# A change to a kernel

A Trainium2 kernel in raw Bass. Each change is traced through the code before it is run; then its result is given, and at the end why.

## The inputs

From the reference program:

~~~python
kernel_name = 'mk_gnn_resnorm_d4_gnn_r32_eda0b3'
~~~

The reference program's inputs, by name, type and shape:

~~~text
x: float32 [3125, 64]
src: int32 [100000]
dst: int32 [100000]
edge_attr_16: float32 [100000, 16]
edge_attr_64: float32 [100000, 64]
edge_attr_9: float32 [100000, 9]
edge_type_64: int32 [100000]
edge_weight1: float32 [100000, 1]
L0_gnn_W_l: float32 [64, 64]
L0_gnn_b_l: float32 [64]
L0_gnn_W_r: float32 [64, 64]
L0_gnn_b_r: float32 [64]
L0_gnn_W_e: float32 [16, 64]
L0_gnn_att: float32 [4, 16]
L0_gnn_bias: float32 [64]
L0_gnn_gamma: float32 [64]
L0_gnn_beta: float32 [64]
L1_gnn_Wq: float32 [64, 128]
L1_gnn_Cqk: float32 [64, 9, 128]
L1_gnn_Cv: float32 [64, 9, 128]
L1_gnn_k_w1: float32 [64, 64]
L1_gnn_k_b1: float32 [64]
L1_gnn_k_w2: float32 [64, 128]
L1_gnn_k_b2: float32 [128]
L1_gnn_v_w1: float32 [64, 64]
L1_gnn_v_b1: float32 [64]
L1_gnn_v_w2: float32 [64, 128]
L1_gnn_v_b2: float32 [128]
L1_gnn_W_out: float32 [128, 64]
L1_gnn_W_self: float32 [64, 64]
L1_gnn_gamma: float32 [64]
L1_gnn_beta: float32 [64]
L2_gnn_Wq: float32 [64, 64]
L2_gnn_bq: float32 [64]
L2_gnn_Wk: float32 [64, 64]
L2_gnn_bk: float32 [64]
L2_gnn_Wv: float32 [64, 64]
L2_gnn_bv: float32 [64]
L2_gnn_Wo: float32 [64, 64]
L2_gnn_bo: float32 [64]
L2_gnn_Wf: float32 [64, 64]
L2_gnn_bf: float32 [64]
L2_gnn_gamma: float32 [64]
L2_gnn_beta: float32 [64]
L3_gnn_basis: float32 [64, 64, 64]
L3_gnn_comp: float32 [64, 64]
L3_gnn_bias: float32 [64]
L3_gnn_res_w: float32 [64, 64]
L3_gnn_res_b: float32 [64]
L3_gnn_gamma: float32 [64]
L3_gnn_beta: float32 [64]
~~~

## The kernel

This version passes the check below. Parts that the changes do not touch are left out, as marked.

~~~python
import concourse.bass as bass
from concourse import mybir
from contextlib import ExitStack
F32 = mybir.dt.float32
I32 = mybir.dt.int32
BF16 = mybir.dt.bfloat16
F32R = mybir.dt.float32r
ALU = mybir.AluOpType
ACT = mybir.ActivationFunctionType
AX = mybir.AxisListType
NODES, EDGES, D = 3125, 100000, 64
P = 128
# ... lines 13 to 15 left out
C = 8
J = 784
NCH = J // C
EPAD = P * J
# ... lines 20 to 22 left out
HEADS = [4, 8, 4, 4]
SUMS = [68, 136, 68, 64]
ROW = [s + h for s, h in zip(SUMS, HEADS)]
# ... lines 26 to 39 left out
def graph_kernel(nc, x, dst_shifted, src, ea16, ea64t, ea9t, etype, ew, w64, we, cfix, w2, b1, b2, wout, vecs, basis,
# ... lines 41 to 51 left out
    relidx = dram("relidx", [P, J], I32)
# ... lines 53 to 56 left out
    def unique(name):
        uses[name] = uses.get(name, 0) + 1
        return name if uses[name] == 1 else f"{name}_{uses[name]}"
    top = ExitStack()
    with top:
        def sb(name, shape, dt=F32, ctx=top):
            return ctx.enter_context(nc.sbuf_tensor(unique(name), shape, dt))
# ... lines 64 to 72 left out
        SAME = sb("SAME", [P, J])
        BREAK = sb("BREAK", [P, J])
# ... lines 75 to 82 left out
        parked = top.enter_context(nc.semaphore("parked"))
# ... lines 84 to 88 left out
        def phase_semaphore(name):
            sem = nc.alloc_semaphore(unique(name))
            open_semaphores.append(sem)
            return sem
# ... lines 93 to 98 left out
        class Steps:
            def __init__(self, eng, sem, base=0):
                self.eng, self.sem, self.base, self.n = eng, sem, base, 0
            def do(self, ins):
                ins.then_inc(self.sem, 1)
                self.n += 1
                return ins
            def wait(self, back=0):
                self.eng.wait_ge(self.sem, self.base + (self.n - back))
# ... lines 108 to 118 left out
        def wait(eng, sem, value):
            if not isinstance(value, int) or value > 0:
                eng.wait_ge(sem, value)
                if eng is nc.sync and not isinstance(value, int):
                    eng.sem_inc(parked, 1)
# ... lines 124 to 129 left out
        BLANKS = J // 56
        spread_zeroed = top.enter_context(nc.semaphore("spread_zeroed"))
        carries_nulled = top.enter_context(nc.semaphore("carries_nulled"))
        segments = dst_shifted[0:EPAD].rearrange("(q s) -> q s", s=SEG)
        with ExitStack() as ctx:
            def s(name):
                return phase_semaphore(name)
            DSTX = sb("DSTX", [P, 2, J], I32, ctx)
            NEXT = sb("NEXT", [P, 2], I32, ctx)
            TYPES = sb("TYPES", [P, 2, J], I32, ctx)
            RIDX = sb("RIDX", [P, J], I32, ctx)
# ... lines 141 to 147 left out
            FB = ctx.enter_context(nc.psum_tensor(unique("FB"), [P, 512], F32))
            PR = [ctx.enter_context(nc.psum_tensor(unique(f"PR{b}"), [P, 512], F32)) for b in range(2)]
# ... lines 150 to 156 left out
            with nc.Block() as block:
                @block.sync
                def _(sp):
                    sp.dma_start(DSTX[:, 0, :], dst_shifted[1:1 + EPAD].rearrange("(p j) -> p j", j=J))\
                      .then_inc(dst_in, 16)
                    sp.dma_start(DSTX[:, 1, :], dst_shifted[0:EPAD].rearrange("(p j) -> p j", j=J))\
                      .then_inc(dst_in, 16)
                    sp.dma_start(NEXT[:, :], dst_shifted[1 + J:1 + J + EPAD].rearrange("(p j) -> p j", j=J)[:, 0:2])\
# ... lines 165 to 213 left out
                def _(v):
# ... lines 215 to 234 left out
                    st.do(nc.vector.tensor_tensor(ST[:, 5, 0:1], DSTX[:, 0, 0:1], DSTX[:, 0, J - 1:J],
# ... lines 236 to 279 left out
        def project(weights, n_out, biases, tables, keep, spread_at=None, spread_tab=spread, width=64):
            per = 512 // n_out
            units = [(k, min(per, K - k)) for k in range(0, K, per)]
            with ExitStack() as ctx:
# ... lines 284 to 287 left out
                PT = [ctx.enter_context(nc.psum_tensor(unique(f"PT{b}"), [P, 512], F32)) for b in range(2)]
                PO = [ctx.enter_context(nc.psum_tensor(unique(f"PO{b}"), [P, 512], F32)) for b in range(4)]
# ... lines 290 to 359 left out
        def project_relations():
            with ExitStack() as ctx:
# ... lines 362 to 371 left out
                PT = [ctx.enter_context(nc.psum_tensor(unique(f"PT{b}"), [P, 512], F32)) for b in range(2)]
                PO = [ctx.enter_context(nc.psum_tensor(unique(f"PO{b}"), [P, 512], F32)) for b in range(6)]
# ... lines 374 to 418 left out
                        pe.wait_ge(rel_lo, 8)
                        for u in range(K * 8):
                            k, g = u // 8, u % 8
                            if u >= 6:
                                w = u - 6
                                pe.wait_ge(act_copied if w % 2 == 0 else dve_copied, w // 2 + 1)
                            for n, w in enumerate((whi, wlo)):
                                last = nc.tensor.matmul(PO[u % 6][:, :], XT2[:, k * P:(k + 1) * P],
                                                        w[:, g * 512:(g + 1) * 512], start=(n == 0), stop=(n == 1))
                            last.then_inc(m_done, 1)
                    @block.scalar
                    def _(act):
                        for g, (k0, m) in enumerate(GROUPS):
                            act.wait_ge(t_done, g + 1)
                            nc.scalar.activation(XT[:, k0 * P:(k0 + m) * P], PT[g % 2][0:64, 0:m * P], ACT.Copy)\
                              .then_inc(t_copied, 1)
                            nc.scalar.activation(XT2[:, k0 * P:(k0 + m) * P], PT[g % 2][:, 0:m * P], ACT.Copy)\
                              .then_inc(t_copied, 1)
                        for g in range(8):
                            act.wait_ge(rel_w, g + 1)
                            nc.scalar.activation(WHI[:, :, 8 * g:8 * g + 8], by_relation(PO[g % 4]), ACT.Copy)\
                              .then_inc(rel_hi, 1)
                        for u in range(0, K * 8, 2):
                            k, g = u // 8, u % 8
                            act.wait_ge(m_done, u + 1)
                            if k >= 2 and g == 0:
                                act.wait_ge(stored[k % 2], 16 * (k // 2))
                            nc.scalar.activation(YS[k % 2][:, g * 512:(g + 1) * 512], PO[u % 6][:, :], ACT.Copy)\
                              .then_inc(act_copied, 1)
                    @block.vector
                    def _(v):
                        for g, (k0, m) in enumerate(GROUPS):
                            v.wait_ge(t_copied, 2 * g + 2)
                            lo = XT2[64:128, k0 * P:(k0 + m) * P]
                            nc.vector.tensor_tensor(lo, PT[g % 2][64:128, 0:m * P], lo.bitcast(F32),
                                                    ALU.subtract).then_inc(t_split, 1)
                        for g in range(8):
                            v.wait_ge(rel_hi, g + 1)
                            nc.vector.tensor_tensor(WLO[:, :, 8 * g:8 * g + 8], by_relation(PO[g % 4]),
                                                    WHI[:, :, 8 * g:8 * g + 8].bitcast(F32),
                                                    ALU.subtract).then_inc(rel_lo, 1)
                        for r in range(4):
                            m = min(8 * r + 8, K) - 8 * r
                            v.wait_ge(res_done, r + 1)
                            nc.vector.tensor_tensor(
                                KEEP[:, 8 * r:8 * r + m, :], PT[r % 2][:, 0:m * 64].rearrange("p (k n) -> p k n", k=m),
                                vec("res_b").unsqueeze(1).to_broadcast([P, m, 64]), ALU.add).then_inc(res_copied, 1)
                        v.wait_ge(res_copied, 4)
                        nc.vector.tensor_scalar(KEEP[:, :, :], KEEP[:, :, :], 0.0, None, ALU.max)\
                          .then_inc(res_copied, 1)
                        for u in range(1, K * 8, 2):
                            k, g = u // 8, u % 8
                            v.wait_ge(m_done, u + 1)
                            if k >= 2 and g == 1:
                                v.wait_ge(stored[k % 2], 16 * (k // 2))
                            nc.vector.tensor_copy(YS[k % 2][:, g * 512:(g + 1) * 512], PO[u % 6][:, :])\
                              .then_inc(dve_copied, 1)
                    @block.sync
                    def _(sp):
                        for a in range(2):
                            sp.dma_start(BASIS[:, 64 * a:64 * a + 64, :], basis).then_inc(basis_in, 16)
                        for k in range(K):
                            sp.wait_ge(act_copied, 4 * k + 4)
                            sp.wait_ge(dve_copied, 4 * k + 4)
                            sp.dma_start(rel_v[k, :, :], YS[k % 2][:, :]).then_inc(stored[k % 2], 16)
                        sp.wait_ge(stored[0], 16 * ((K + 1) // 2))
                        sp.wait_ge(stored[1], 16 * (K // 2))
        def row_view(tab, t):
            return tab.rearrange("(p j) f -> p j f", j=J)[:, bass.ds(t * C, C), :]
        def before(n, b):
            return n - (1 - b)
        class Edges:
            def __init__(self, ctx, layer, tables, indices):
                self.layer, self.tables, self.indices = layer, tables, indices
                self.H, self.R = HEADS[layer], SUMS[layer]
                self.FE = self.H * CH
                self.weights = self.R > self.FE
                self.running_max = layer < 2
                self.ctx = ctx
                self.N_READY = 9 if layer == 0 else 7
# ... lines 499 to 508 stand in the diff
                self.T1 = sb("T1", [P, C, self.FE], F32, ctx)
                self.idx_in, self.attr_in, self.stored = (
                    [self.sem(f"{name}{b}") for b in range(2)] for name in ("idx_in", "attr_in", "stored"))
                self.rows_in = [[self.sem(f"rows{g}_in{b}") for b in range(2)] for g in range(len(tables))]
                self.ready, self.a_steps, self.b_steps = self.sem("ready"), self.sem("a_steps"), self.sem("b_steps")
                self.args_ready, self.exps_ready = self.sem("args_ready"), self.sem("exps_ready")
                self.decays_ready, self.scanned = self.sem("decays_ready"), self.sem("scanned")
# ... lines 516 to 523 stand in the diff
                    self.raw_turned, self.held, self.expanded = (self.sem("raw_turned"), self.sem("held"),
                                                                 self.sem("expanded"))
                    self.x_steps, self.first_in = self.sem("x_steps"), self.sem("first_in")
            def sem(self, name):
# ... lines 528 to 533 stand in the diff
                fills = [(SC[1][:, :, :], 0.0), (MS[1][:, :, :], NEG), (self.BR[:, :, :], NEG)]
                fills += [(self.DEC[b][:, :, :], 0.0) for b in range(2)]
                if self.layer == 0:
                    fills += [(self.HOLD[b][:, :, :], 0.0) for b in range(2)]
                fills += [(self.OUT[b][:, :, self.R:], 0.0) for b in range(2)]
                for ap, value in fills:
                    nc.gpsimd.memset(ap, value).then_inc(self.ready, 1)
                assert len(fills) == self.N_READY, len(fills)
            def first_rows(self, pool, table):
                pool.indirect_dma_start(out=self.FIRST[:, :], out_offset=None, in_=table,
                                        in_offset=bass.IndirectOffsetOnAxis(ap=FIRST_DST[:, 0:1], axis=0))\
                    .then_inc(self.first_in, 16)
            def load_spread(self, sp, t, n, b, first):
                if not first:
                    wait(sp, self.raw_turned, t - 1)
                sp.dma_start(self.RAW[b][:, :, :], row_view(spread, t)).then_inc(self.raw_in[b], 16)
            def turn(self, act, t, n, b, first):
                wait(act, self.raw_in[b], (n + 1) * 16)
                if not first:
                    wait(act, self.expanded, t - 1)
                nc.scalar.activation(self.XI[b][:, :, 1:1 + C], self.RAW[b][:, :, :].rearrange("p j f -> p f j"),
                                     ACT.Copy).then_inc(self.raw_turned, 1)
                if self.layer == 2:
                    self.same_factors(act, t, b, first)
                else:
                    act.sem_inc(parked, 1)
                    nc.scalar.activation(self.HOLD[b][:, :, 1:1 + C],
                                         SAME[:, bass.ds(t * C, C)].unsqueeze(1).to_broadcast([P, 64, C]),
                                         ACT.Copy).then_inc(self.held, 1)
            def expand(self, v, t, n, b, first):
                st = Steps(v, self.x_steps, t)
                if first:
                    wait(v, self.first_in, 16)
                    before_ = self.FIRST[:, :].unsqueeze(2)
                else:
                    before_ = self.XE[1 - b][:, :, C:C + 1]
                st.do(nc.vector.tensor_copy(self.XI[b][:, :, 0:1], before_))
                st.wait()
                wait(v, self.raw_turned, t + 1)
                if self.layer == 2:
                    wait(v, self.decays_ready, t + 1)
                else:
                    wait(v, self.held, t + 1)
                flat = lambda ap: ap.rearrange("p f j -> p (f j)")
                nc.vector.tensor_tensor_scan(flat(self.XE[b][:, :, :]), flat(self.HOLD[b][:, 0:64, :]),
                                             flat(self.XI[b][:, :, :]), 0.0, ALU.mult, ALU.add)\
                    .then_inc(self.expanded, 1)
                wait(v, self.expanded, t + 1)
            def gathers(self, pool):
                def step(t, n, b, first, last):
                    wait(pool, self.idx_in[b], (n + 1) * (16 * len(self.indices)))
                    if not first:
                        wait(pool, self.scanned, t - 1)
                    pool.sem_inc(parked, 1)
                    for c in range(C):
                        for g, (tab, _, which) in enumerate(self.tables):
                            pool.indirect_dma_start(
                                out=self.G[g][b][:, c, :], out_offset=None, in_=tab,
                                in_offset=bass.IndirectOffsetOnAxis(ap=self.IDX[which][b][:, c:c + 1], axis=0),
                            ).then_inc(self.rows_in[g][b], 16)
                chunks(pool, step)
            def load_indices(self, sp, t, n, b, first):
                if not first:
                    for g in range(len(self.tables)):
                        wait(sp, self.rows_in[g][b], n * (16 * C))
                for name, source in self.indices.items():
                    sp.dma_start(self.IDX[name][b][:, :], source[:, bass.ds(t * C, C)])\
                      .then_inc(self.idx_in[b], 16)
            def maxima(self, v, st, t, n, b, first):
                nc_v, H = nc.vector, self.H
                st.do(nc_v.tensor_copy(self.LG[:, :, 0:1], MS[1 - b][:, 0:H, C:C + 1]))
                st.wait()
                if not first:
                    wait(v, self.copied_out, (t - 1) * 2)
                flat = lambda ap: ap.rearrange("p h j -> p (h j)")
                st.then(nc_v.tensor_tensor_scan(flat(MS[b][:, 0:H, :]), flat(self.BR[:, :, :]),
                                                flat(self.LG[:, :, :]), 0.0, ALU.add, ALU.max))
                if not first:
                    wait(v, self.exps_ready, t)
                st.do(nc_v.tensor_tensor(self.ARG[:, 0, :, :], MS[b][:, 0:H, 0:C], MS[b][:, 0:H, 1:1 + C],
                                         ALU.subtract))
                st.then(nc_v.tensor_tensor(self.ARG[:, 1, :, :], self.LG[:, :, 1:1 + C], MS[b][:, 0:H, 1:1 + C],
                                           ALU.subtract))
                nc_v.tensor_tensor(self.ARG[:, 0, :, :], self.ARG[:, 0, :, :], self.BR[:, :, 1:1 + C], ALU.add)\
                    .then_inc(self.args_ready, 1)
            def breaks(self, st, t):
                st.do(nc.vector.tensor_scalar(self.BR[:, :, 1:1 + C],
                                              BREAK[:, bass.ds(t * C, C)].unsqueeze(1)
                                              .to_broadcast([P, self.H, C]), 1.0, None, ALU.mult))
            def sums(self, v, t, n, b, first, rows, weight=None):
                H, FE, R = self.H, self.FE, self.R
                st = Steps(v, self.b_steps, t * (3 if self.weights else 2))
                wait(v, self.decays_ready, (t + 1) * self.n_decays())
                if self.layer == 2:
                    wait(v, self.exps_ready, t + 1)
                if weight is None:
                    w = self.EX[b][:, 1, :, :].unsqueeze(2).to_broadcast([P, H, CH, C])
                    st.do(nc.vector.tensor_tensor(
                        self.MSG[:, 0:FE, 1:1 + C].rearrange("p (h c) j -> p h c j", c=CH),
                        rows.rearrange("p j (h c) -> p h c j", c=CH), w, ALU.mult))
                    st.do(nc.vector.tensor_copy(self.MSG[:, FE:R, 1:1 + C], self.EX[b][:, 1, :, :]))
                else:
                    st.do(nc.vector.tensor_tensor(self.MSG[:, :, 1:1 + C], rows.rearrange("p j f -> p f j"),
                                                  weight.unsqueeze(1).to_broadcast([P, FE, C]), ALU.mult))
                st.do(nc.vector.tensor_copy(self.MSG[:, :, 0:1], SC[1 - b][:, 0:R, C:C + 1]))
                st.wait()
                if not first:
                    wait(v, self.copied_out, (t - 1) * self.n_copies())
                flat = lambda ap: ap.rearrange("p r j -> p (r j)")
                nc.vector.tensor_tensor_scan(flat(SC[b][:, 0:R, :]), flat(self.DEC[b][:, :, :]),
                                             flat(self.MSG[:, :, :]), 0.0, ALU.mult, ALU.add)\
                    .then_inc(self.scanned, 1)
                wait(v, self.scanned, t + 1)
            def n_decays(self):
                return 2 if self.running_max else 1
            def n_copies(self):
                return 2 if self.running_max else 1
            def factors(self, act, t, n, b, first):
                H, FE, R = self.H, self.FE, self.R
                if self.layer != 3:
                    wait(act, self.args_ready, t + 1)
                if not first:
                    wait(act, self.scanned, t - 1)
                if self.running_max:
                    nc.scalar.activation(self.EX[b][:, :, :, :], self.ARG[:, :, :, :], ACT.Exp)\
                      .then_inc(self.exps_ready, 1)
                    wait(act, self.exps_ready, t + 1)
                    decay = self.EX[b][:, 0, :, :]
                    nc.scalar.activation(self.DEC[b][:, 0:FE, 1:1 + C].rearrange("p (h c) j -> p h c j", c=CH),
                                         decay.unsqueeze(2).to_broadcast([P, H, CH, C]), ACT.Copy)\
                      .then_inc(self.decays_ready, 1)
                    nc.scalar.activation(self.DEC[b][:, FE:R, 1:1 + C], decay, ACT.Copy)\
                      .then_inc(self.decays_ready, 1)
                    return
                if self.layer == 2:
                    nc.scalar.activation(self.EX[b][:, 1, :, :], self.ARG[:, 1, :, :], ACT.Exp)\
# ... lines 670 to 672 left out
            def same_factors(self, act, t, b, first):
# ... lines 674 to 676 left out
                nc.scalar.activation(self.DEC[b][:, :, 1:1 + C],
                                     SAME[:, bass.ds(t * C, C)].unsqueeze(1).to_broadcast([P, self.R, C]),
                                     ACT.Copy)\
                  .then_inc(self.decays_ready, 1)
            def store_rows(self, act, t, n, b, early):
                R, H = self.R, self.H
# ... lines 683 to 685 left out
                nc.scalar.activation(self.OUT[b][:, :, 0:R], SC[b][:, 0:R, 1:1 + C].rearrange("p r j -> p j r"),
                                     ACT.Copy).then_inc(self.copied_out, 1)
                if self.running_max:
                    nc.scalar.activation(self.OUT[b][:, :, R:R + H],
                                         MS[b][:, 0:H, 1:1 + C].rearrange("p r j -> p j r"), ACT.Copy)\
                      .then_inc(self.copied_out, 1)
                wait(act, self.copied_out, (t + 1) * self.n_copies())
                act.dma_start(row_view(scan_tabs[self.layer], t), self.OUT[b][:, :, :])\
# ... lines 694 to 697 left out
        def edges_0(src_ap):
            with ExitStack() as ctx:
                e = Edges(ctx, 0, [(xl_tab, 64, "src")], {"src": src_ap})
                ATTR = e.pair("ATTR", [P, C, 16])
                ATTR_T = sb("ATTR_T", [P, P], F32, ctx)
                WE8 = sb("WE8", [P, C, 64], F32, ctx)
                EAT = e.pair("EAT", [P, 512])
                HT = e.pair("HT", [P, 2, 512])
                WKV = e.pair("WKV", [P, C, 256])
# ... lines 707 to 713 left out
                attr_t, attr_c, projected, we_in, cleared = (e.sem("attr_t"), e.sem("attr_c"), e.sem("projected"),
                                                             e.sem("we_in"), e.sem("cleared"))
                proj_used = e.sem("proj_used")
                w_in, w2_blank, b2_steps, b2_in = e.sem("w_in"), e.sem("w2_blank"), e.sem("b2_steps"), e.sem("b2_in")
                ZQ = sb("ZQ", [P, C, 128], F32, ctx)
                zq_ready, spread_q_zeroed = e.sem("zq_ready"), e.sem("spread_q_zeroed")
                eat_in, wkv_stored = ([e.sem(f"{name}{b}") for b in range(2)] for name in ("eat_in", "wkv_stored"))
                hidden, rectified, wkv_done, wkv_out = (e.sem("hidden"), e.sem("rectified"), e.sem("wkv_done"),
                                                        e.sem("wkv_out"))
                with nc.Block() as block:
# ... lines 724 to 851 left out
                    def _(v):
# ... lines 853 to 861 left out
                        def logits(t, n, b, first):
                            T, LG = e.T1, e.LG
                            st = Steps(v, e.a_steps, t * 9)
                            wait(v, e.rows_in[0][b], (n + 1) * (16 * C))
                            st.then(nc.vector.tensor_tensor(T[:, :, :], e.G[0][b][:, :, :],
                                                            e.XE[b][:, :, 1:1 + C].rearrange("p f j -> p j f"),
                                                            ALU.add))
                            wait(v, projected, t + 1)
                            nc.vector.tensor_tensor(T[:, :, :], T[:, :, :],
                                                    PROJ[:, :].rearrange("p (j f) -> p j f", j=C),
                                                    ALU.add).then_inc(proj_used, 1)
                            wait(v, proj_used, t + 1)
                            st.then(nc.vector.scalar_tensor_tensor(out=T[:, :, :], in0=T[:, :, :], scalar=0.2,
                                                                   in1=T[:, :, :], op0=ALU.mult, op1=ALU.max))
                            st.then(nc.vector.tensor_tensor(T[:, :, :], T[:, :, :],
                                                            vec("att").unsqueeze(1).to_broadcast([P, C, 64]),
                                                            ALU.mult))
                            if not first:
                                wait(v, e.args_ready, t)
                            e.breaks(st, t)
                            st.do(nc.vector.tensor_reduce(LG[:, :, 1:1 + C].rearrange("p h j -> p j h"),
                                                          T[:, :, :].rearrange("p j (h c) -> p j h c", c=CH),
                                                          AX.X, ALU.add))
                            e.maxima(v, st, t, n, b, first)
                            assert st.n == 9, st.n
                        def step(t, n, b, first, last):
                            e.expand(v, t, n, b, first)
                            logits(t, n, b, first)
                            e.sums(v, t, n, b, first, e.G[0][b][:, :, :])
                        chunks(v, step)
        def edges_2(src_ap):
            with ExitStack() as ctx:
                e = Edges(ctx, 2, [(kv_tab, 128, "src")], {"src": src_ap})
                with nc.Block() as block:
                    @block.sync
                    def _(sp):
                        def step(t, n, b, first, last):
                            e.load_indices(sp, t, n, b, first)
                            e.load_spread(sp, t, n, b, first)
                        chunks(sp, step)
                    @block.gpsimd
                    def _(pool):
                        e.constants()
                        e.first_rows(pool, q2_tab)
                        e.gathers(pool)
                    @block.scalar
                    def _(act):
                        wait(act, e.ready, e.N_READY)
                        def step(t, n, b, first, last):
                            if first:
                                e.turn(act, t, n, b, True)
                            e.factors(act, t, n, b, first)
                            if not last:
                                e.turn(act, t + 1, n + b, 1 - b, False)
                            e.store_rows(act, t, n, b, first)
                        chunks(act, step)
                        e.drain_stores(act)
                    @block.vector
                    def _(v):
                        wait(v, e.ready, e.N_READY)
                        def scores(t, n, b, first):
                            st = Steps(v, e.a_steps, t * 3)
                            wait(v, e.rows_in[0][b], (n + 1) * (16 * C))
                            st.then(nc.vector.tensor_tensor(e.T1[:, :, :], e.G[0][b][:, :, 0:64],
                                                            e.XE[b][:, :, 1:1 + C].rearrange("p f j -> p j f"),
                                                            ALU.mult))
                            st.then(nc.vector.tensor_reduce(e.LG[:, :, 0:C].rearrange("p h j -> p j h"),
                                                            e.T1[:, :, :].rearrange("p j (h c) -> p j h c", c=CH),
                                                            AX.X, ALU.add))
                            st.then(nc.vector.tensor_scalar(e.LG[:, :, 0:C], e.LG[:, :, 0:C], 1.0 / D ** 0.5, -5.0,
                                                            ALU.mult, ALU.max))
                            if not first:
                                wait(v, e.exps_ready, t)
                            nc.vector.tensor_scalar(e.ARG[:, 1, :, :], e.LG[:, :, 0:C], 5.0, None, ALU.min)\
                              .then_inc(e.args_ready, 1)
                        def step(t, n, b, first, last):
                            e.expand(v, t, n, b, first)
                            scores(t, n, b, first)
                            e.sums(v, t, n, b, first, e.G[0][b][:, :, 64:128])
                        chunks(v, step)
# ... lines 942 to 953 stand in the diff
                        e.constants()
                        e.gathers(pool)
                    @block.scalar
                    def _(act):
                        wait(act, e.ready, e.N_READY)
                        def step(t, n, b, first, last):
                            e.factors(act, t, n, b, first)
                            e.store_rows(act, t, n, b, first)
                        chunks(act, step)
                        e.drain_stores(act)
                    @block.vector
# ... lines 965 to 970 stand in the diff
                        chunks(v, step)
        def edges_1(src_ap):
            with ExitStack() as ctx:
                e = Edges(ctx, 1, [(x1_tab, 128, "src")], {"src": src_ap})
                WKV = e.pair("WKV", [P, C, 256])
                Q = e.pair("Q", [P, C, 128])
                FIRST_Q = sb("FIRST_Q", [P, 128], F32, ctx)
                SRC = sb("SRC", [P, J], I32, ctx)
                HERE = e.pair("HERE", [P, C], I32)
                SAME_HERE = e.pair("SAME_HERE", [P, C])
                SHB, XF = e.pair("SHB", [P, 5, C * P]), e.pair("XF", [P, 5, C * P])
                RW = e.pair("RW", [P, C, 256])
                CF = sb("CF", [P, 5, 256], F32, ctx)
                XT = ctx.enter_context(nc.psum_tensor(unique("XT"), [P, C * P], F32))
                COLS = [e.bank(f"COLS{i}") for i in range(4)]
                turned, made = e.sem("turned"), e.sem("made")
                sh_in = [e.sem(f"sh_in{b}") for b in range(2)]
                col_done, col_used = e.sem("col_done"), e.sem("col_used")
                wkv_in, q_in = ([e.sem(f"{name}{b}") for b in range(2)] for name in ("wkv_in", "q_in"))
                first_q_in, q_steps, q_expanded = e.sem("first_q_in"), e.sem("q_steps"), e.sem("q_expanded")
                w_in, cleared = e.sem("w_in"), e.sem("cleared")
                src_in, here = e.sem("src_in"), e.sem("here")
                asked, weighted = e.sem("asked"), e.sem("weighted")
                with nc.Block() as block:
                    @block.sync
                    def _(sp):
                        sp.dma_start(SRC[:, :], src_ap).then_inc(src_in, 16)
                        for ap, source in ((CF[:, 0:4, :], cfix[0:512, :].rearrange("(k p) n -> p k n", p=P)),
                                           (CF[0:64, 4, :], cfix[512:576, :])):
                            sp.dma_start(ap, source).then_inc(w_in, 16)
                        def step(t, n, b, first, last):
                            if not first:
                                wait(sp, made, t * 2 - 2)
                            sp.dma_start(SHB[b][0:64, :, :].rearrange("p k n -> p (k n)"),
                                         ea9t[bass.ds(t, 1), 0, :].to_broadcast([64, 5 * C * P]))\
                              .then_inc(sh_in[b], 16)
                            sp.dma_start(SHB[b][64:128, 0:4, :].rearrange("p k n -> p (k n)"),
                                         ea9t[bass.ds(t, 1), 1, 0:4 * C * P].to_broadcast([64, 4 * C * P]))\
                              .then_inc(sh_in[b], 16)
                            if not first:
                                wait(sp, col_used, t * 4 - 4)
                            sp.dma_start(WKV[b][:, :, :], row_view(wkv_tab, t)).then_inc(wkv_in[b], 16)
                            if not first:
                                wait(sp, q_expanded, t)
                                wait(sp, asked, t - 1)
                            sp.dma_start(Q[b][:, :, :], row_view(spread_q, t)).then_inc(q_in[b], 16)
                        chunks(sp, step)
                    @block.gpsimd
                    def _(pool):
                        e.constants()
                        pool.indirect_dma_start(out=FIRST_Q[:, :], out_offset=None, in_=q1_tab,
                                                in_offset=bass.IndirectOffsetOnAxis(ap=FIRST_DST[:, 0:1], axis=0))\
                            .then_inc(first_q_in, 16)
                        wait(pool, src_in, 16)
                        def messages(t, n, b):
                            wait(pool, e.exps_ready, t + 1)
                            wait(pool, col_used, t * 4 + 4)
                            wait(pool, e.scanned, t)
                            nc.gpsimd.tensor_tensor(
                                e.MSG[:, 0:128, 1:1 + C].rearrange("p (h c) j -> p h c j", c=CH),
                                RW[b][:, :, 128:256].rearrange("p j (h c) -> p h c j", c=CH),
                                e.EX[b][:, 1, :, :].unsqueeze(2).to_broadcast([P, 8, CH, C]), ALU.mult)\
                              .then_inc(weighted, 1)
                        def step(t, n, b, first, last):
                            if not first:
                                wait(pool, e.rows_in[0][b], n * (16 * C))
                                wait(pool, q_expanded, t - 1)
                            nc.gpsimd.tensor_copy(HERE[b][:, :], SRC[:, bass.ds(t * C, C)]).then_inc(here, 1)
                            nc.gpsimd.tensor_copy(SAME_HERE[b][:, :], SAME[:, bass.ds(t * C, C)]).then_inc(here, 1)
                            wait(pool, here, t * 2 + 2)
                            if not first:
                                wait(pool, turned, t - 1)
                            pool.sem_inc(parked, 1)
                            for col in range(C):
                                if col == 4 and (not isinstance(t, int) or t >= 4):
                                    messages(t - 4, n - 2, b)
                                pool.indirect_dma_start(
                                    out=e.G[0][b][:, col, :], out_offset=None, in_=x1_tab,
                                    in_offset=bass.IndirectOffsetOnAxis(ap=HERE[b][:, col:col + 1], axis=0),
                                ).then_inc(e.rows_in[0][b], 16)
# ... lines 1051 to 1102 left out
                    def _(v):
# ... lines 1104 to 1155 left out
                        def sums(t, n, b, first):
# ... lines 1157 to 1159 left out
                            st.do(nc.vector.tensor_copy(e.MSG[:, 128:136, 1:1 + C], e.EX[b][:, 1, :, :]))
                            st.do(nc.vector.tensor_copy(e.MSG[:, :, 0:1], SC[1 - b][:, :, C:C + 1]))
# ... lines 1162 to 1166 left out
                            nc.vector.tensor_tensor_scan(flat(SC[b][:, :, :]), flat(e.DEC[b][:, :, :]),
                                                         flat(e.MSG[:, :, :]), 0.0, ALU.mult, ALU.add)\
# ... lines 1169 to 1194 left out
        def finish_layer(layer):
            H, R, WD = HEADS[layer], SUMS[layer], ROW[layer]
            FE = H * CH
            has_weights = R > FE
            groups = H // 4
            GR = 64 + 4 * has_weights
            with ExitStack() as ctx:
                def s(name):
                    return phase_semaphore(name)
                def bank(name):
                    return ctx.enter_context(nc.psum_tensor(unique(name), [P, 512], F32))
                GN = sb("GN", [P, K, WD], F32, ctx)
                GC = sb("GC", [P, K, WD], F32, ctx)
                MX = sb("MX", [P, K, H], F32, ctx)
# ... lines 1209 to 1229 left out
                tab = carry_tabs[layer]
                project_agg = layer in (1, 2)
                units = GROUPS
                N = slice(0, NP)
                with nc.Block() as block:
                    @block.gpsimd
                    def _(pool):
                        for k in range(K):
                            pool.indirect_dma_start(
                                out=GN[N, k, :], out_offset=None, in_=scan_tabs[layer],
# ... lines 1240 to 1249 left out
                    def _(sp):
                        sp.wait_ge(carried, 16)
                        sp.dma_start(GC[:, :, :], tab.rearrange("(p k) f -> p k f", k=K)).then_inc(carry_in, 16)
                        if layer == 3:
# ... lines 1254 to 1257 left out
                    def _(pe):
# ... lines 1259 to 1267 left out
                        if project_agg:
                            weights = WO_T[:, :] if layer == 1 else wcol("Wo")
# ... lines 1270 to 1286 left out
                        if layer != 2:
# ... lines 1288 to 1292 left out
                    def _(act):
# ... lines 1294 to 1297 left out
                        nc.scalar.activation(GN[N, :, R:WD], GN[N, :, R:WD], ACT.Exp).then_inc(merge_exp, 1)
                        nc.scalar.activation(GC[N, :, R:WD], GC[N, :, R:WD], ACT.Exp).then_inc(merge_exp, 1)
# ... lines 1300 to 1306 left out
                        if layer != 2:
                            act.wait_ge(bn_var, 1)
                            nc.scalar.activation(SM[:, 3, :], SM[:, 3, :], ACT.Sqrt).then_inc(bn_sd, 1)
                        if layer == 0:
                            act.wait_ge(gelu_in, 1)
                            nc.scalar.activation(Y[N, :, :], Y[N, :, :], ACT.Gelu).then_inc(gelu_out, 1)
                        for n in range(2 if layer == 2 else 1):
# ... lines 1314 to 1316 left out
                    def _(v):
# ... lines 1318 to 1320 left out
                        for g in range(groups):
# ... lines 1322 to 1325 left out
                            if layer < 2:
# ... lines 1327 to 1358 left out
                            nv.tensor_copy(CROW[:, R + 4 * g:R + 4 * g + 4], CB[:, P:P + 64:CH])\
# ... lines 1360 to 1362 left out
                        st.then(tt(MX[N, :, :], GN[N, :, R:WD], GC[N, :, R:WD], ALU.max))
                        st.then(tt(GN[N, :, R:WD], GN[N, :, R:WD], MX[N, :, :], ALU.subtract))
                        tt(GC[N, :, R:WD], GC[N, :, R:WD], MX[N, :, :], ALU.subtract).then_inc(merge_arg, 1)
                        v.wait_ge(merge_exp, 2)
                        for G in (GN, GC):
                            fac = G[N, :, R:WD]
                            st.do(tt(G[N, :, 0:FE].rearrange("p k (h c) -> p k h c", c=CH),
                                     G[N, :, 0:FE].rearrange("p k (h c) -> p k h c", c=CH),
                                     fac.unsqueeze(3).to_broadcast([NP, K, H, CH]), ALU.mult))
                            if has_weights:
                                st.do(tt(G[N, :, FE:R], G[N, :, FE:R], fac, ALU.mult))
                        st.wait()
                        st.then(tt(GN[N, :, 0:R], GN[N, :, 0:R], GC[N, :, 0:R], ALU.add))
                        st.then(tt(GN[N, :, 0:R], GN[N, :, 0:R],
                                   HAS[N, :].unsqueeze(2).to_broadcast([NP, K, R]), ALU.mult))
                        if has_weights:
                            st.then(nv.tensor_scalar(GN[N, :, FE:R], GN[N, :, FE:R], 1.0 if layer == 2 else 1e-16,
                                                     None, ALU.add))
                            st.then(nv.reciprocal(MX[N, :, :], GN[N, :, FE:R]))
                            agg = GN[N, :, 0:FE].rearrange("p k (h c) -> p k h c", c=CH)
                            st.then(tt(agg, agg, MX[N, :, :].unsqueeze(3).to_broadcast([NP, K, H, CH]), ALU.mult))
                        if project_agg:
# ... lines 1385 to 1391 left out
                            if layer == 2:
                                st.then(tt(Y[N, :, :], Y[N, :, :], over_nodes(vec("bo")), ALU.add))
                        elif layer == 0:
# ... lines 1395 to 1411 left out
                        if layer == 2:
# ... lines 1413 to 1417 left out
                        else:
# ... lines 1419 to 1431 left out
                            st.then(tt(SM[:, 5, :], SM[:, 4, :], vec(f"gamma{layer}"), ALU.mult))
                            st.then(tt(Y[N, :, :], Y[N, :, :], over_nodes(SM[:, 5, :]), ALU.mult))
                            st.then(tt(Y[N, :, :], Y[N, :, :], over_nodes(vec(f"beta{layer}")), ALU.add))
                        if layer == 0:
# ... lines 1436 to 1438 left out
                        rs = layer_norm(Y[N, :, :], 2 if layer == 2 else 1)
# ... lines 1440 to 1471 left out
def kernel(**inputs):
# ... lines 1473 to 1477 left out
    def padded(v, rows):
        return np.concatenate([v, np.zeros((rows - v.shape[0],) + v.shape[1:], v.dtype)])
# ... lines 1480 to 1483 left out
    arrays = {
        "x": padded(a["x"], NPAD),
        "dst_shifted": np.concatenate([np.full(1, -1, np.int32), dst, np.full(EPAD - EDGES + J, NODES, np.int32)]),
        "src": padded(a["src"].astype(np.int32), EPAD).reshape(P, J),
# ... lines 1488 to 1492 left out
        "etype": padded(a["edge_type_64"].astype(np.int32), EPAD).reshape(P, J),
        "ew": padded(a["edge_weight1"], EPAD).reshape(P, J),
# ... lines 1495 to 1516 left out
~~~

## The check

Each version is built for the chip and then run in the instruction-level simulator with its race detector on. The run must end, and the outputs must be finite and agree with the reference within bounds. A version can fail by a data race, a semaphore race, a deadlock, NaN or inf, wrong values, a read of memory that it has not written, or a refusal by the build. The simulator fills memory that was never written with NaN and refuses most reads of bytes that still belong to an earlier tile.

## Change 1, to the kernel above

~~~diff
--- before.py
+++ after.py
@@ -499,10 +499,11 @@
                 H, R = self.H, self.R
                 self.IDX = {n: self.pair(f"IDX_{n}", [P, C], I32) for n in indices}
                 self.G = [self.pair(f"G{g}", [P, C, w]) for g, (_, w, _) in enumerate(tables)]
-                self.MSG = sb("MSG", [P, R, 1 + C], F32, ctx)
+                self.MSG = (self.wide("MSG", R) if layer > 1 else sb("MSG", [P, R, 1 + C], F32, ctx))
                 self.DEC = self.pair("DEC", [P, R, 1 + C])
                 self.OUT = self.pair("OUT", [P, C, R + H])
-                self.EX = self.pair("EX", [P, 2, H, C])
+                if layer != 2:
+                    self.EX = self.pair("EX", [P, 2, H, C])
                 self.ARG = sb("ARG", [P, 2, H, C], F32, ctx)
                 self.LG = sb("LG", [P, H, 1 + C], F32, ctx)
                 self.BR = sb("BR", [P, H, 1 + C], F32, ctx)
@@ -516,8 +517,15 @@
                 self.copied_out = self.sem("copied_out")
                 if layer in (0, 2):
                     self.RAW = self.pair("RAW", [P, C, 64])
-                    self.XI = self.pair("XI", [P, 64, 1 + C])
-                    self.XE = self.pair("XE", [P, 64, 1 + C])
+                    if layer == 0:
+                        self.XI = self.pair("XI", [P, 64, 1 + C])
+                        self.XE = self.pair("XE", [P, 64, 1 + C])
+                    else:
+                        self.XI = [self.wide(f"XI{b}", 64) for b in range(2)]
+                        rows_and_factors = ctx.enter_context(nc.psum_tensor(unique("XE"), [P, 1024], F32))
+                        self.XE = [rows_and_factors[:, 0:64 * (1 + C)].rearrange("p (f j) -> p f j", j=1 + C)] * 2
+                        self.EX = [rows_and_factors[:, 640 + 64 * b:704 + 64 * b]
+                                   .rearrange("p (a h j) -> p a h j", a=2, h=H) for b in range(2)]
                     self.HOLD = self.pair("HOLD", [P, 64, 1 + C]) if layer == 0 else self.DEC
                     self.FIRST = sb("FIRST", [P, 64], F32, ctx)
                     self.raw_in = [self.sem(f"raw_in{b}") for b in range(2)]
@@ -528,6 +536,9 @@
                 return phase_semaphore(name)
             def pair(self, name, shape, dt=F32):
                 return [sb(f"{name}{b}", shape, dt, self.ctx) for b in range(2)]
+            def wide(self, name, rows):
+                two_banks = self.ctx.enter_context(nc.psum_tensor(unique(name), [P, 1024], F32))
+                return two_banks[:, 0:rows * (1 + C)].rearrange("p (r j) -> p r j", j=1 + C)
             def bank(self, name):
                 return self.ctx.enter_context(nc.psum_tensor(unique(name), [P, 512], F32))
             def constants(self):
@@ -942,12 +953,13 @@
         def edges_3():
             with ExitStack() as ctx:
                 e = Edges(ctx, 3, [(rel_tab, 64, "rel")], {"rel": relidx})
-                EW = sb("EW", [P, J], F32, ctx)
-                ew_in = e.sem("ew_in")
+                EW_IN = sb("EW_IN", [P, J], F32, ctx)
+                EW = ctx.enter_context(nc.psum_tensor(unique("EW"), [P, 1024], F32))
+                ew_in, ew_turned = e.sem("ew_in"), e.sem("ew_turned")
                 with nc.Block() as block:
                     @block.sync
                     def _(sp):
-                        sp.dma_start(EW[:, :], ew).then_inc(ew_in, 16)
+                        sp.dma_start(EW_IN[:, :], ew).then_inc(ew_in, 16)
                         chunks(sp, lambda t, n, b, first, last: e.load_indices(sp, t, n, b, first))
                     @block.gpsimd
                     def _(pool):
@@ -965,6 +977,10 @@
                     def _(v):
                         wait(v, e.ready, e.N_READY)
                         wait(v, ew_in, 16)
+                        for a in (0, 512):
+                            nc.vector.tensor_copy(EW[:, a:min(a + 512, J)], EW_IN[:, a:min(a + 512, J)])\
+                              .then_inc(ew_turned, 1)
+                        wait(v, ew_turned, 2)
                         def step(t, n, b, first, last):
                             wait(v, e.rows_in[0][b], (n + 1) * (16 * C))
                             e.sums(v, t, n, b, first, e.G[0][b][:, :, :], EW[:, bass.ds(t * C, C)])
~~~

### Trace

1. The diff, hunk by hunk.
- Hunk 1: `MSG` becomes a PSUM tensor through `wide` for layers 2 and 3; the SBUF pair `EX` is dropped for layer 2.
- Hunk 2: layer 2 only: `XI[0]` and `XI[1]` become two PSUM tensors of [P, 1024]; one more PSUM tensor `rows_and_factors` holds a single `XE` (both list entries are the same view) and both `EX[b]`.
- Hunk 3: the helper `wide` allocates [P, 1024] fp32, two banks, and views the first `rows * (1 + C)` columns.
- Hunk 4: layer 3: `ew` is loaded to SBUF `EW_IN`; `EW` becomes [P, 1024] in PSUM; new semaphore `ew_turned`.
- Hunk 5: VectorE copies `EW_IN` to `EW` in two pieces and waits for `ew_turned` at 2.

2. Shapes and space. C = 8, J = 784, NCH = 98. Layer 2 has H = 4, R = 68 and, from the 64-wide rows, FE = 64. `MSG` takes 68 × 9 = 612 columns of 1024; each `XI` takes 64 × 9 = 576. Does layer 2 fit in 8 banks? `MSG` 2, `XI0` 2, `XI1` 2, `XE` 2 make exactly 8, and the printed `edges_2` allocates no other PSUM. Layer 3 uses `MSG` 2 and `EW` 2, four banks. Whether an outer scope holds PSUM is left out; every printed PSUM allocation belongs to a phase's own `ctx`.

3. Layout of `rows_and_factors`. A bank holds 512 fp32 columns. `XE` covers columns 0 to 575: all of the first bank and columns 512 to 575 of the second. `EX[0]` is 640 to 703 and `EX[1]` is 704 to 767, each 64 = 2 × 4 × 8 values. The bytes are disjoint, but `XE` and both `EX` share the second bank on all 128 partitions.

4. Who touches that bank. VectorE writes `XE` in the scan of `expand`, reads it in the first product of `scores` and, after the first trip, in the copy of `before_` in `expand`, and reads `EX[b][:, 1, :, :]` in `sums`. ScalarE writes it in `factors`: `nc.scalar.activation(self.EX[b][:, 1, :, :], self.ARG[:, 1, :, :], ACT.Exp)`. The Trainium skill, page "PSUM — Partial Sum Buffer", states that two engines on one bank and quadrant at once collide even at disjoint columns. The question is whether Exp(t) can overlap any of these.
- t = 0: Exp waits `args_ready` ≥ 1. VectorE posts that at the end of `scores(0)`, after `wait(v, self.expanded, 1)` and after the `st.then` on the `XE` product. The body of `then` is left out; its use reads as do plus wait. Exp(0) therefore follows both `XE` accesses.
- `sums(0)` waits `decays_ready` ≥ 1 and, for layer 2, `exps_ready` ≥ 1 before its first instruction. The increment after Exp is on left-out lines; the wait is printed. VectorE is idle until Exp(0) ends, and `expand(1)` comes later still.
- t = 50: Exp waits `args_ready` ≥ 51, which follows `wait(v, self.scanned, 50)` at the end of `sums(49)`, so the reads of `EX[1]` are complete. `sums(50)` waits `exps_ready` ≥ 51.
- t = 97 repeats this with 98.
The bank alternates strictly between the engines, so this suspicion closes on `wait(v, self.exps_ready, t + 1)`.

5. `XI[b]` between ScalarE and VectorE. `turn(t)` writes `XI[b][:, :, 1:9]` on ScalarE. `expand(t)` on VectorE runs:
- `st.do(nc.vector.tensor_copy(self.XI[b][:, :, 0:1], before_))`
- `st.wait()`
- `wait(v, self.raw_turned, t + 1)`
The copy to column 0 is issued before the wait on `raw_turned`. In SBUF the two writes were disjoint bytes. They now interleave with a period of 9 columns over both banks of `XI[b]`, on all partitions. Does anything else order them?

6. First trip, t = 0, b = 0. ScalarE waits `e.ready`, then `wait(act, self.raw_in[0], 16)`, then writes `XI[0][:, :, 1:9]`. VectorE waits `e.ready`, then `wait(v, self.first_in, 16)`, then writes `XI[0][:, :, 0:1]`. These are two independent DMAs, from the sync queue and from GpSimd. ScalarE has waited on no VectorE semaphore and VectorE on no ScalarE semaphore at that point. Two engines write the same PSUM banks with nothing between them.

7. Later trips. `turn(t + 1)` waits `raw_in[1 - b]` and, its `first` argument being `False`, `expanded` ≥ t, which is `expand(t - 1)`, the earlier user of that buffer. It is issued after `factors(t)`, whose Exp releases `sums(t)`.
- For t + 1 = 1: the copy in `expand(1)` follows `sums(0)`, which waited `decays_ready` ≥ 1 (from `same_factors(0)`) and `exps_ready` ≥ 1. Both precede `turn(1)` on ScalarE, so neither covers it.
- For t + 1 = 51: `sums(50)` waits `decays_ready` ≥ 51 and `exps_ready` ≥ 51; `turn(51)` posts `raw_turned` 52 and `decays_ready` 52, waited for only after the copy.
- For t + 1 = 97 the counts are 97 waited against 98 posted.
The pair of writes into `XI[b]` is unordered on every trip. This is a bank conflict.

8. Operand legality. The same skill page allows a VectorE instruction at most one tensor input from PSUM.
- Scan in `expand`: `HOLD` is `DEC` (SBUF), `XI` is PSUM; one.
- Copy from `XE[1 - b][:, :, C:C + 1]`: one.
- Product in `scores`: `G` SBUF, `XE` PSUM; one.
- Product in `sums`: `rows` SBUF, `w` from `EX` or `EW` PSUM; one.
- Scan in `sums`: `DEC` SBUF, `MSG` PSUM; one.
All PSUM writes are fp32. The Trainium skill, page "Advanced Engine Details and Errata", states that trn2 reads several banks in one instruction. GpSimd's `fills` name `SC`, `MS`, `BR`, `DEC`, `OUT`, and `HOLD` for layer 0 only, all SBUF; the GpSimd write to `e.MSG` is in layer 1, which keeps SBUF. No DMA names a PSUM tensor.

9. The single `XE`. `expand(t)` copies column 8 of the previous result into `XI[b]`, and `st.wait()` precedes the scan that overwrites `XE`. The read in `scores(t - 1)` ended at its `st.then`. The carried value is unchanged.

10. First writes. `MSG` rows 0:64 and 64:68 at columns 1:9 and column 0 are written in `sums` before `st.wait()` and the scan. Only VectorE touches `MSG` in layers 2 and 3. Only half 1 of `EX[b]` is written and read in layer 2.

11. Layer 3. The copies cover 0:512 and 512:784, after `wait(v, ew_in, 16)`; two increments meet `wait(v, ew_turned, 2)`. The last chunk reads 776:784, inside what was written. ScalarE never names `EW`.

12. Weighing. Space fits exactly, operands are legal as printed, values are unchanged, and no wait count moves, so no deadlock follows. The shared `XE` and `EX` bank is closed by `args_ready` and `exps_ready`. The fault that remains is steps 5 to 7: ScalarE's write of `XI[b][:, :, 1:1 + C]` and VectorE's write of `XI[b][:, :, 0:1]` share banks and are unordered from chunk 0 of `edges_2` on. The forecast is a PSUM bank conflict, reported as a data race.

Verdict before the run: it fails with a data race (chance of passing: 14 in 100).

### Result

The version failed with a data race.

~~~text
PsumBankConflict: PSUM bank conflict (core 0): DVE WRITE(XI0_2) and the earlier Activation WRITE(XI0_2) both use PSUM bank 2, partitions 0-31, and nothing orders them: the earlier instruction is Activation instruction #2099 and engine DVE is only synchronized with Activation instructions through #2098.
Prior Instruction I-4721 : ACT Activation wait:S[raw_in0_2]>=16 out=[dt.float32@XI0_2_set+1:[[1024, 128], [9, 64], [1, 8]]] in=[dt.float32@RAW0_2_set:[[512, 128], [1, 64], [64, 8]], 0, 1, 0] func=ActivationFunctionType.Copy  update:S[raw_turned_2]++1
Current Instruction I-4849 : DVE TensorCopy wait:S[first_in_2]>=16 out=[dt.float32@XI0_2_set:[[1024, 128], [9, 64]]] in=[dt.float32@FIRST_2_set:[[64, 128], [1, 64]]]  update:S[x_steps_2]++1
~~~

## Trying a fix

Steps 5 and 6 found this fault: the DVE TensorCopy I-4849, behind `first_in_2` only, and Activation #2099 (I-4721), behind `raw_in0_2`, both write `XI0_2`, bank 2. DVE is synchronized through #2098. The copy must wait for `raw_turned`, on later trips too.

~~~diff
--- before.py
+++ after.py
@@ -579,7 +579,7 @@
                 else:
                     before_ = self.XE[1 - b][:, :, C:C + 1]
+                wait(v, self.raw_turned, t + 1)
                 st.do(nc.vector.tensor_copy(self.XI[b][:, :, 0:1], before_))
                 st.wait()
-                wait(v, self.raw_turned, t + 1)
                 if self.layer == 2:
                     wait(v, self.decays_ready, t + 1)
~~~

`raw_turned` at `t + 1` now puts the copy after the write of `turn(t)`. In the other direction `turn(t + 1)` already waits for `expanded` at `t`, the last use of its buffer. No count moves, and no printed wait of `turn` depends on the copy it now precedes, so no deadlock is expected, in layer 0 either. A hidden conflict over `XE` and `EX`, or a refused operand in layer 3, stays possible but unlikely. Chance of passing: 88 in 100.

The patched version passed the check.

The run confirms that the moved wait cures the fault, and that space and operands passed; a chip run was not made. Hunks 4 and 5 of layer 3 were not tested alone, so they are not proven singly. The patch gives up the overlap of the column 0 copy with the write of `turn`. Layer 0 pays this too, though its `XI` is in SBUF and needs no such order. The same wait moved for layer 2 alone would leave layer 0 as it was; that form was not run.

## Why change 1 failed

The rule comes from the Trainium skill, page "PSUM — Partial Sum Buffer": two engines on one bank and quadrant at once collide, even at disjoint columns. Before the change the same lines were safe because `XI` was in SBUF, where disjoint bytes needed no order. By that page a chip is harmed whenever the two writes overlap in time: a collision error, and colliding writes mostly dropped (not run).

The trace in hindsight. The forecast was right. Steps 5 and 6 decided it. The unordered later trips of step 7 follow from the code but were not shown by the failing run, which stopped at the first chunk; the moved wait covers them too. Step 2 left PSUM in outer scopes open, and step 4 rested on the left-out body of `then` and the left-out increment of `exps_ready`. The patched version keeps those lines, so space fits and the shared `XE` and `EX` bank drew no objection in the simulator. The trace named no second fault, and the run of the patched version showed none.

To carry over. When a buffer moves from SBUF to PSUM, list every engine that touches each of its banks and check that each cross-engine pair of accesses to one bank and quadrant, two reads included, is ordered, even on disjoint columns that needed no wait in SBUF.
